# A change to a kernel

A Trainium2 kernel in raw Bass for eight cores. Each change is traced through the code before it is run; then its result is given, and at the end why.

## The inputs

From the reference program:

~~~python
kernel_name = 'mk_cond_resid_d4_seqx_r8_c6db6d'
~~~

The reference program's inputs, by name, type and shape, before any split over the cores:

~~~text
x: float32 [8, 128, 512]
itok_B_1_7: int32 [8]
itok_Bx16_0_63: int32 [8, 16]
itok_B_207_1644: int32 [8]
itok_B_0_2: int32 [8]
pos_BxS: int32 [8, 128]
itok_B_0_7: int32 [8]
mask_BxS_bf1: bool [8, 128]
L0_cond_weight: float32 [512, 512]
L0_cond_bias: float32 [512]
L0_cond_lora_a_weights: float32 [8, 16, 512]
L0_cond_lora_b_weights: float32 [8, 512, 16]
L0_cond_scaling_factors: float32 [8]
L1_cond_Wq: float32 [4096, 512]
L1_cond_Wk: float32 [1024, 512]
L1_cond_Wv: float32 [1024, 512]
L1_cond_Wo: float32 [512, 4096]
L1_cond_q_norm_w: float32 [128]
L1_cond_k_norm_w: float32 [128]
L1_cond_k_cache: float32 [64, 32, 8, 128]
L1_cond_v_cache: float32 [64, 32, 8, 128]
L2_cond_W: float32 [512, 512]
L2_cond_lora_A: float32 [5, 512, 32]
L2_cond_lora_B_w: float32 [512, 32]
L3_cond_wq: float32 [512, 4096]
L3_cond_wk: float32 [512, 1024]
L3_cond_wv: float32 [512, 1024]
L3_cond_wo: float32 [4096, 512]
L3_cond_aq: float32 [8, 512, 16]
L3_cond_bq: float32 [8, 16, 4096]
L3_cond_ak: float32 [8, 512, 16]
L3_cond_bk: float32 [8, 16, 1024]
L3_cond_av: float32 [8, 512, 16]
L3_cond_bv: float32 [8, 16, 1024]
L3_cond_ao: float32 [8, 4096, 16]
L3_cond_bo: float32 [8, 16, 512]
~~~

## The kernel

This version passes the check below. Parts that the changes do not touch are left out, as marked.

~~~python
from contextlib import ExitStack
import numpy as np
import concourse.bass as bass
from concourse import mybir
F32 = mybir.dt.float32
F32R = mybir.dt.float32r
I32 = mybir.dt.int32
U8 = mybir.dt.uint8
ALU = mybir.AluOpType
ACT = mybir.ActivationFunctionType
NCORES = 8
B, S, DM = 8, 128, 512
P = 128
CH = DM // P
HD = 128
HALF = HD // 2
G, HG = 8, 4
QW = HG * HD
KVW = 2 * HD
PW = QW + KVW
PAGES, PSIZE, NPP = 64, 32, 16
CACHE = NPP * PSIZE
CC = CACHE // P
KEYS = CACHE + S
KH = KEYS // 2
NCH = CC + 1
GPG = 2
ADAPTERS0, ADAPTERS2, ADAPTERS3 = 8, 5, 8
RANK0, RANK2, RANK3 = 16, 32, 16
OW = DM + RANK3
OH = OW // 2
BLOCK = 32
STACK = 3 * BLOCK
# ... lines 34 to 40 left out
PI_1 = 6.28125
PI_2 = round((TWO_PI - PI_1) * 2.0**21) / 2.0**21
PI_3 = TWO_PI - PI_1 - PI_2
SIN_MAX = 3.1415925
# ... lines 45 to 50 stand in the diff
class Pair:
    def __init__(self, hi, lo):
        self.hi, self.lo = hi, lo
    def __getitem__(self, key):
        return Pair(self.hi[key], self.lo[key])
class AttentionSems:
    def __init__(self, sem, layer):
        self.q_done = sem(layer + "_q_done")
        self.kv_done = sem(layer + "_kv_done")
        self.q_sb = sem(layer + "_q_sb")
        self.kv_sb = sem(layer + "_kv_sb")
        self.v_hi = sem(layer + "_v_hi")
# ... lines 63 to 99 left out
class DenseSems:
    def __init__(self, sem, layer):
        self.a_in = sem(layer + "_a_in")
        self.a_hi = sem(layer + "_a_hi")
        self.a_split = sem(layer + "_a_split")
        self.b_in = sem(layer + "_b_in")
        self.low_done = sem(layer + "_low_done")
        self.low_sb = sem(layer + "_low_sb")
        self.sum_done = sem(layer + "_sum_done")
        self.x_added = sem(layer + "_x_added")
def build(nc, d, out):
    with ExitStack() as ctx:
# ... lines 112 to 117 left out
        def sem(name):
            return ctx.enter_context(nc.semaphore(name))
        x = sb("x", [P, DM])
        xT = pair("xT", [P, CH, S])
        xT_f = sb("xT_f", [P, CH, S])
        w_in_st = sb("w_in_st", [P, IN_SLOTS, PW])
        w_in = pair("w_in", [P, 2, CH, PW])
        w_out = sb("w_out", [P, OUT_GROUPS, HG, OW])
        kv_st = sb("kv_st", [P, 2, CC, GPG * KVW])
        v = pair("v", [P, 2, NCH, HD])
        kT = pair("kT", [P, KEYS])
        qT = pair("qT", [P, QW])
# ... lines 130 to 140 left out
        mask1 = sb("mask1", [P, KEYS])
# ... lines 142 to 149 left out
        freqs = sb("freqs", [P, 2, HALF])
        ang = probs[:, 0, 0:2 * HALF]
        turns, part = (probs[:, 1, i * 4 * HALF:(i + 1) * 4 * HALF].rearrange("p (k e) -> p k e", k=2) for i in range(2))
        args = probs[:, 3, 0:4 * HALF].rearrange("p (k e) -> p k e", k=2)
        sines = sb("sines", [P, 2, 2, HALF])
        norm_w = sb("norm_w", [P, 4, HALF])
        norm_n = sb("norm_n", [P, 2, HALF])
        key_i = probs[:, 2, 0:CACHE].bitcast(I32)
        key_f = rope_b[:, 0:CACHE]
# ... lines 159 to 161 left out
        a0 = sb("a0", [P, CH * RANK0])
        a2_st = sb("a2_st", [P, CH * RANK2])
        a2 = pair("a2", [P, CH * RANK2])
        a3_st = sb("a3_st", [P, CH * 3 * RANK3])
        a3 = pair("a3", [P, CH, 2 * BLOCK])
        b_dense = sb("b_dense", [RANK2, DM + 1])
        lora_scale = b_dense[0:RANK0, DM:DM + 1]
# ... lines 169 to 171 left out
        b3 = sb("b3", [STACK, 2, PW], F32R)
# ... lines 173 to 179 left out
        tp0, tp1, pq, po = ps("tp0"), ps("tp1"), ps("pq"), ps("po")
        sc = [ps("sc0", 1024), ps("sc1", 1024)]
        kcT_ps, qT_ps, kT_ps1, kT_ps3 = (sc[1][:, 512:1024], sc[1][:, 0:QW], sc[0][:, 512:512 + S],
                                         tp1[:, KVW:KVW + S])
        pkv = tp1[:, 0:KVW]
        o_ps1, o_ps3 = pq[:], sc[1][:, 512:1024]
        po2 = sc[0][:, 512:512 + OH]
        pT_ps = [tp0[:], tp1[:], sc[0][:, 0:512], tp0[:], tp1[:]]
        dense_ps = sc[0][:, 0:DM]
        low3_ps = tp0[0:2 * BLOCK, 0:S]
        flipped = [bank[:, 0:2 * S].rearrange("p (c s) -> p c s", c=2) for bank in (tp0, tp1)]
# ... lines 191 to 196 stand in the diff
        kv_in = [sem("kv_in0"), sem("kv_in1")]
        b3_placed = [sem("b3_placed0"), sem("b3_placed1")]
        b3_in, b3_zeroed, b3_hi_made, b3_split = (sem(n) for n in ("b3_in", "b3_zeroed", "b3_hi_made", "b3_split"))
        a3_in, ao_in, bo_in = (sem(n) for n in ("a3_in", "ao_in", "bo_in"))
# ... lines 201 to 204 left out
        norms_made, a3_zeroed, a3_hi, a3_split = (sem(n) for n in (
            "norms_made", "a3_zeroed", "a3_hi", "a3_split"))
# ... lines 207 to 210 left out
            "final_low", "final_t", "final_sb", "final_sum", "x_final", "out_stored"))
        D0, A1, D2, A3 = DenseSems(sem, "d0"), CachedSems(sem, "a1"), DenseSems(sem, "d2"), AdaptedSems(sem, "a3")
        def out_arrived(m, h):
            return w_out_arrived[m % OUT_GROUPS][h], 16 * (m // OUT_GROUPS + 1)
# ... lines 215 to 222 stand in the diff
            else:
                A, g = (A1, n - WQKV1_AT) if n < W2_AT else (A3, n - WQKV3_AT)
                eng.wait_ge(A.q_done, g + 1)
                eng.wait_ge(A.kv_done, g + 1)
        def split_count(n):
            return n - FIRST_SPLIT + 1
        def wait_in_free(eng, n):
            if n - 2 >= FIRST_SPLIT:
                wait_multiplied(eng, n - 2)
        def in_hi(eng, copy, n, c):
            slot, arrived = in_slot(n, c)
            wait_in_free(eng, n)
            eng.wait_ge(w_in_arrived[slot], arrived)
            w = in_width(n)
            copy(w_in.hi[:, n % 2, c, 0:w], w_in_st[:, slot, 0:w]).then_inc(w_in_hi[c], 1)
        def in_lo(eng, ops, n, c):
            slot, _ = in_slot(n, c)
            eng.wait_ge(w_in_hi[c], split_count(n))
            w = in_width(n)
            ops.tensor_tensor(w_in.lo[:, n % 2, c, 0:w], w_in_st[:, slot, 0:w],
                              w_in.hi[:, n % 2, c, 0:w].bitcast(F32), ALU.subtract)\
               .then_inc(w_in_split[c], 1)
        def wait_out_free(eng, m, h):
            used = m - OUT_GROUPS
            if used >= 0:
                A, g = (A1, used) if used < G else (A3, used - G)
                eng.wait_ge(A.out_done, HG * g + h + 1)
        def three(outp, left, right, start, stop):
            nc.tensor.matmul(outp, left.hi, right.hi, start=start, stop=False)
            nc.tensor.matmul(outp, left.hi, right.lo, start=False, stop=False)
            return nc.tensor.matmul(outp, left.lo, right.hi, start=False, stop=stop)
        def normalise(ops, first, end):
            p = probs[:, first:end, :]
            r = recip[:, first:end].rearrange("p (h o) -> p h o", o=1).to_broadcast([P, end - first, KEYS])
            return ops.tensor_tensor(p, p, r, ALU.mult)
        def o_of(g):
            return roped[:, 0:QW] if g == G - 1 else oT[:]
        def kv_of(g, at, width):
            lo = (g % GPG) * KVW + at
            return kv_st[:, (g // GPG) % 2, :, lo:lo + width]
        def kv_arrived(g):
            return kv_in[(g // GPG) % 2], 16 * CC * (g // GPG // 2 + 1)
        block = ctx.enter_context(nc.Block())
# ... lines 266 to 275 stand in the diff
                    if used >= FIRST_SPLIT:
                        sp.wait_ge(w_in_split[c], split_count(used))
# ... lines 278 to 283 stand in the diff
            def place_b3(g):
                if g >= 2:
                    sp.wait_ge(A3.q_done, g - 1)
                    sp.wait_ge(A3.kv_done, g - 1)
                for i, part in enumerate((b3_lo, b3_hi, b3_hi)):
                    for below, lo, hi in ((0, 0, QW + HD), (RANK3, QW + HD, PW)):
                        at = i * BLOCK + below
# ... lines 291 to 306 stand in the diff
                    sp.wait_ge(b3_split, 1)
                    sp.wait_ge(b3_zeroed, 1)
                    place_b3(0)
                    place_b3(1)
                load_in(WQKV1_AT + g + 4)
                load_out(g + 1)
            load_in(WQKV3_AT + 3)
            for g in range(G - 1):
                if g + 2 < G:
                    place_b3(g + 2)
                if g + 4 < G:
                    load_in(WQKV3_AT + g + 4)
                load_out(G + g + 1)
            for half in range(2):
                at = slice(half * DM // 2, (half + 1) * DM // 2)
                sp.wait_ge(x_final, half + 1)
                sp.dma_start(out[:, at], x[:, at]).then_inc(out_stored, 16)
            sp.wait_ge(out_stored, 32)
        @block.tensor
        def _(pe):
# ... lines 327 to 330 left out
            def keep_warm(n):
                transposes([(po[:, 0:P], ident[:])] * n)
# ... lines 333 to 336 left out
                    transposes([(flipped[half][:, i], x[:, (2 * half + i) * P:(2 * half + i + 1) * P])
                                for i in range(2)]).then_inc(t_done, 1)
            def low_rank(bank, a, cols, last_of):
# ... lines 340 to 353 stand in the diff
            def weigh(bank, n, lo, hi, stop, flips=None, between=None):
                for c in range(CH):
                    if flips is not None:
                        pe.wait_ge(t_hi, 2 * (flips - 2) - 1 + c // 2)
                    pe.wait_ge(w_in_split[c], split_count(n))
                    w = w_in[:, n % 2, c, lo:hi]
                    nc.tensor.matmul(bank, xT.hi[:, c], w.hi, start=(c == 0), stop=False)
                    nc.tensor.matmul(bank, xT.hi[:, c], w.lo, start=False, stop=False)
                if flips is not None:
                    pe.wait_ge(t_lo, 2 * (flips - 2))
                if between is not None:
                    between()
                for c in range(CH):
                    last = nc.tensor.matmul(bank, xT.lo[:, c], w_in.hi[:, n % 2, c, lo:hi],
                                            start=False, stop=stop and c == CH - 1)
                return last
            def dense0():
                def low_ranks():
                    pe.wait_ge(D0.a_in, 16)
                    for c in range(CH):
                        last = nc.tensor.matmul(tp1[0:RANK0, 0:S], a0[:, c * RANK0:(c + 1) * RANK0], xT_f[:, c],
                                                start=(c == 0), stop=(c == CH - 1))
                    last.then_inc(D0.low_done, 1)
                weigh_whole(dense_ps, W0_AT, 0, DM, False, 1, low_ranks)
                pe.wait_ge(D0.b_in, 16)
                pe.wait_ge(bias_in, 16)
                pe.wait_ge(half_made, 1)
                pe.wait_ge(D0.low_sb, 1)
                nc.tensor.matmul(dense_ps, low[0:RANK0 + 1], b_dense[0:RANK0 + 1, 0:DM], start=False, stop=True)\
                    .then_inc(D0.sum_done, 1)
                keep_warm(4)
                flip_x(D0.x_added)
                keep_warm(5)
            def dense2():
# ... lines 388 to 390 left out
                weigh(dense_ps, W2_AT, 0, DM, False, 3, low_ranks)
                pe.wait_ge(D2.b_in, 16)
                pe.wait_ge(D2.low_sb, 1)
                nc.tensor.matmul(dense_ps, low[0:RANK2], b_dense[0:RANK2, 0:DM], start=False, stop=True)\
                    .then_inc(D2.sum_done, 1)
                flip_x(D2.x_added)
                keep_warm(5)
            def attention(A, cached):
                first_in, first_out = (WQKV1_AT, 0) if cached else (WQKV3_AT, G)
                o_ps, kT_ps = (o_ps1, kT_ps1) if cached else (o_ps3, kT_ps3)
# ... lines 401 to 404 left out
                        .then_inc(A.kc_t, 1)
                def project_kv(g):
                    n = first_in + g
# ... lines 408 to 413 stand in the diff
                    if not cached:
                        if g == 0:
                            pe.wait_ge(low3_hi, 5)
                            pe.wait_ge(low3_lo, 2)
# ... lines 418 to 429 stand in the diff
                    if not cached:
                        if g == 0:
                            pe.wait_ge(low3_hi, 3)
                            pe.wait_ge(low3_lo, 1)
                        pe.wait_ge(b3_placed[g % 2], B3_PLACED * (g // 2 + 1))
                        last = nc.tensor.matmul(pq[:], low3[:, 0], b3[:, g % 2, 0:QW], start=False, stop=True)
                    last.then_inc(A.q_done, 1)
                def low_ranks3():
                    pe.wait_ge(a3_split, 2)
                    for c in range(CH):
                        last = three(low3_ps, a3[:, c], xT[:, c], c == 0, c == CH - 1)
                    last.then_inc(low3_done, 1)
                def flip_q(g):
                    pe.wait_ge(A.roped_done, 2 if cached and g == 0 else 2 * g + 1)
                    transposes([(qT_ps[:, h * P:(h + 1) * P], roped[:, h * HD:(h + 1) * HD])
                                for h in range(HG)]).then_inc(A.qk_t, 1)
                def flip_k(g):
                    pe.wait_ge(A.roped_done, 2 * g + 2)
                    if not cached:
                        pe.wait_ge(A.v_hi, g + 1)
                    transposes([(kT_ps, roped[:, QW:QW + HD])]).then_inc(A.qk_t, 1)
                def scores(g, heads):
                    for h in heads:
                        q = qT[:, h * HD:(h + 1) * HD]
                        if cached:
                            if h >= 2:
                                pe.wait_ge(A.masked, HG * g + h - 1)
                            for i, (ql, kr) in enumerate(((q.hi, kT.hi), (q.hi, kT.lo), (q.lo, kT.hi))):
# ... lines 458 to 465 left out
                    if not cached:
                        last.then_inc(A.score_done, 1)
                def project_out(g, heads):
                    banks = ((po[:], 0, DM),) if cached else ((po[:, 0:OH], 0, OH), (po2, OH, OW))
                    m = first_out + g
                    pe.wait_ge(A.o_sb, g + 1)
                    if not cached:
                        pe.wait_ge(A.ao_sb, g + 1)
                    for h in heads:
                        pe.wait_ge(*out_arrived(m, h))
                        for bank, lo, hi in banks:
                            last = nc.tensor.matmul(bank, o_of(g)[:, h * HD:(h + 1) * HD], w_out[:, m % OUT_GROUPS, h, lo:hi],
# ... lines 478 to 484 left out
                def times_v(g, c, chunks):
                    if c == 0:
                        if cached and g > 0:
                            pe.wait_ge(A.q_sb, min(g + 2, G))
                            pe.wait_ge(A.rope_a, min(g + 3, G + 1))
                        if cached:
                            pe.wait_ge(A.vc_lo, g + 1)
                        pe.wait_ge(A.v_lo, g + 1)
                    pe.wait_ge(A.p_lo, chunks * g + c + 1)
                    three(po[:] if cached and g == 0 else o_ps, v[:, g % 2, c if cached else CC], pT[:, c % 3], c == 0, c == chunks - 1)\
                        .then_inc(A.pv_done, 1)
                def step1(g):
                    last = g == G - 1
                    if g == 1:
                        pe.wait_ge(x1_hi, 1)
                        pe.wait_ge(x1_lo, 1)
# ... lines 501 to 511 stand in the diff
                        project_out(g - 1, [0, 1, 2])
                    pe.wait_ge(A.scaled, 2 * g + (1 if last else 2))
                    if last:
# ... lines 515 to 517 left out
                    if not last:
                        pe.wait_ge(A.kv_sb, g + 2)
                        pe.wait_ge(A.v_hi, g + 2)
# ... lines 521 to 537 left out
                def step3(g):
# ... lines 539 to 541 left out
                    if not last:
                        project_q(g + 1)
# ... lines 544 to 546 left out
                    if not last:
                        project_kv(g + 1)
# ... lines 549 to 559 left out
                    times_v(g, 0, 1)
                    if last:
                        project_out(g - 1, [3])
                    if g == 0:
# ... lines 564 to 587 stand in the diff
            dense2()
            attention(A3, False)
            pe.wait_ge(final_low, 1)
            nc.tensor.matmul(tp0[0:RANK3, 0:S], o_low[:], ident[:], start=True, stop=True,
# ... lines 592 to 594 left out
            for half in range(2):
                at = slice(half * DM // 2, (half + 1) * DM // 2)
                nc.tensor.matmul((tp1, pq)[half][:, 0:DM // 2], o_lowT, b_dense[0:RANK3, at], start=True, stop=True)\
                    .then_inc(final_sum, 1)
        @block.scalar
        def _(act):
            def copy(o, i, **kw):
                return nc.scalar.activation(o, i, ACT.Copy, **kw)
            def flip_whole(n):
                for half in range(2):
                    act.wait_ge(t_done, 2 * n - 1 + half)
                    copy(xT_f[:, 2 * half:2 * half + 2], flipped[half]).then_inc(t_f, 1)
            def flip_hi(n):
                for half in range(2):
                    act.wait_ge(t_done, 2 * n - 1 + half)
                    copy(xT.hi[:, 2 * half:2 * half + 2], flipped[half]).then_inc(t_hi, 1)
            def low_of(D, rank, scale):
                act.wait_ge(D.low_done, 1)
                act.wait_ge(half_made, 1)
                copy(low[0:rank], tp1[0:rank, 0:S], scale=scale).then_inc(D.low_sb, 1)
            def take_kv(A, g):
# ... lines 616 to 618 left out
                copy(qkv[:, QW:PW], pkv).then_inc(A.kv_sb, 1)
                copy(v.hi[:, g % 2, CC, :], pkv[:, HD:KVW]).then_inc(A.v_hi, 1)
            def take_q(A, g):
                act.wait_ge(A.q_done, g + 1)
                copy(qkv[:, 0:QW], pq[:]).then_inc(A.q_sb, 1)
            def keys_hi(g):
                act.wait_ge(A1.kc_t, g + 1)
                copy(kT.hi[:, 0:CACHE], kcT_ps).then_inc(A1.kc_hi, 1)
            def values_hi(g):
                act.wait_ge(*kv_arrived(g))
                copy(v.hi[:, g % 2, 0:CC, :], kv_of(g, HD, HD)).then_inc(A1.vc_hi, 1)
            def take_flipped_q(A, g, q):
                act.wait_ge(A.qk_t, 2 * g + 1)
                copy(q, qT_ps).then_inc(A.qk_hi, 1)
            def take_flipped_k(A, g, k, kT_ps):
                act.wait_ge(A.qk_t, 2 * g + 2)
                copy(k, kT_ps).then_inc(A.qk_hi, 1)
# ... lines 636 to 640 left out
            def p_hi(A, g, c, chunks):
                act.wait_ge(A.p_t, chunks * g + c + 1)
                copy(pT.hi[:, c % 3, :], pT_ps[c]).then_inc(A.p_hi, 1)
            def scale_heads(g, heads):
                for h in heads:
                    if h % 2 == 0:
                        act.wait_ge(A1.recip_done, 2 * g + h // 2 + 1)
                    copy(probs[:, h, :], probs[:, h, :], scale=recip[:, h:h + 1]).then_inc(A1.scaled, 1)
            def step1(g):
                last = g == G - 1
                between = g > 0 and not last
                if between:
                    in_hi(act, copy, g + 3, 3)
                exp(A1, g, 0, KEYS)
                exp(A1, g, 1, KEYS)
# ... lines 656 to 662 stand in the diff
                exp(A1, g, 3, KEYS)
                if g == 0:
                    scale_heads(g, range(2))
                if last:
                    scale_heads(g, [2])
# ... lines 668 to 682 stand in the diff
                    split_b3()
                if not last:
                    take_flipped_k(A1, g + 1, kT.hi[:, CACHE:KEYS], kT_ps1)
                if g + 2 < G:
                    in_hi(act, copy, g + 4, 2)
                act.wait_ge(A1.pv_done, NCH * g + NCH)
                copy(o_of(g), po[:] if g == 0 else o_ps1).then_inc(A1.o_sb, 1)
            def split_b3():
                act.wait_ge(b3_in, 16)
                copy(b3_all.hi, b3_st).then_inc(b3_hi_made, 1)
            def step3(g):
# ... lines 694 to 696 left out
                if 0 < g < G - 2:
                    for c in range(2):
                        in_hi(act, copy, WQKV3_AT + g + 2, c)
                if not last:
                    take_q(A3, g + 1)
# ... lines 702 to 707 left out
                if not last:
                    take_flipped_q(A3, g + 1, qT3[:])
                    take_flipped_k(A3, g + 1, kT3[:], kT_ps3)
                if g + 3 < G:
                    in_hi(act, copy, WQKV3_AT + g + 3, 2)
# ... lines 713 to 738 stand in the diff
                in_hi(act, copy, WQKV3_AT, c)
            flip_hi(3)
            low_of(D2, RANK2, LORA_SCALING2)
            flip_hi(4)
            for c in range(2):
                in_hi(act, copy, WQKV3_AT + 1, c)
            act.wait_ge(low3_done, 1)
            copy(low3_hi_q_kv[:], low3_ps).then_inc(low3_hi, 1)
            act.wait_ge(low3_hi, 1)
            for m in range(2):
                hi = low3_hi_q_kv[m * BLOCK:(m + 1) * BLOCK].bitcast(F32)
                for part in range(2):
                    copy(low3[part * BLOCK:(part + 1) * BLOCK, m], hi).then_inc(low3_hi, 1)
            take_q(A3, 0)
            take_kv(A3, 0)
            for c in range(2, CH):
                in_hi(act, copy, WQKV3_AT + 2, c)
            take_flipped_q(A3, 0, qT3[:])
            take_flipped_k(A3, 0, kT3[:], kT_ps3)
            for c in range(2):
                in_hi(act, copy, WQKV3_AT + 2, c)
# ... lines 760 to 762 left out
            copy(o_lowT, tp0[0:RANK3, 0:S]).then_inc(final_sb, 1)
        @block.vector
        def _(dve):
# ... lines 766 to 771 left out
            def lo_part(dst, src, hi_sem, value, lo_sem):
                dve.wait_ge(hi_sem, value)
                vec.tensor_tensor(dst.lo, src, dst.hi.bitcast(F32), ALU.subtract).then_inc(lo_sem, 1)
# ... lines 775 to 777 left out
            def split_a(D, st, dst):
                dve.wait_ge(D.a_in, 16)
                vec.tensor_copy(dst.hi[:], st[:]).then_inc(D.a_hi, 1)
                lo_part(dst[:], st[:], D.a_hi, 1, D.a_split)
            def add_to_x(bank, added):
                for half in range(2):
                    at = slice(half * DM // 2, (half + 1) * DM // 2)
                    vec.tensor_tensor(x[:, at], x[:, at], bank[:, at], ALU.add).then_inc(added, 1)
            def add_sum(D):
                dve.wait_ge(D.sum_done, 1)
                add_to_x(dense_ps, D.x_added)
# ... lines 789 to 796 left out
            def turns_of_angles():
# ... lines 798 to 800 left out
                dve.wait_ge(const_in, 16)
# ... lines 802 to 832 left out
            def cache_mask():
                vec.tensor_scalar(mask1[:, 0:CACHE], key_f, small_f[:, N_ROWS:N_ROWS + 1], MASKED1,
# ... lines 835 to 838 left out
            def keys_lo(g):
                lo_part(kT[:, 0:CACHE], kcT_ps, A1.kc_hi, g + 1, A1.kc_lo)
            def q_lo(g):
                lo_part(qT[:], qT_ps, A1.qk_hi, 2 * g + 1, A1.qk_lo)
            def k_lo(g):
                lo_part(kT[:, CACHE:KEYS], kT_ps1, A1.qk_hi, 2 * g + 2, A1.qk_lo)
            def p_lo(A, g, c, chunks):
                lo_part(pT[:, c % 3, :], pT_ps[c], A.p_hi, chunks * g + c + 1, A.p_lo)
            def product(dst, src, at, table, lo, hi, n, whole=qkv):
                view = lambda t, a: t[:, at:at + n * HD].rearrange("p (h e) -> p h e", e=HD)[:, :, a:a + hi - lo]
                return vec.tensor_tensor(view(dst, lo), view(whole, src),
                                         table[:, :, lo:hi].to_broadcast([P, n, hi - lo]), ALU.mult)
            def norm_sums(g, heads=range(HG + 1)):
                dve.wait_ge(A1.q_sb, g + 1)
                for h in heads:
                    if h == HG:
                        dve.wait_ge(A1.kv_sb, g + 1)
                    head = qkv[:, h * HD:(h + 1) * HD]
                    again = head if h == HG else pq[:, h * HD:(h + 1) * HD]
# ... lines 858 to 865 left out
            def rope_k0():
                dve.wait_ge(A1.kv_sb, 1)
                norm_sum0(HG, qT3[:, 0:HD])
                product(rope_a, 0, QW, cos_k, 0, HD, 1).then_inc(A1.rope_a, 1)
                dve.wait_ge(A1.rope_a, 1)
                dve.wait_ge(A1.rope_b, 1)
                vec.tensor_tensor(roped[:, QW:QW + HD], rope_a[:, QW:QW + HD], rope_b[:, QW:QW + HD], ALU.add)\
                   .then_inc(A1.k_added, 1)
            def rope_q0():
                dve.wait_ge(A1.q_sb, 1)
                product(rope_a, 0, 0, cos_q, 0, HD, HG)
                product(rope_b, 0, 0, sin_q, HALF, HD, HG).then_inc(A1.rope_a, 1)
# ... lines 878 to 883 stand in the diff
                dve.wait_ge(A1.summed, (HG + 1) * (g + 1))
                product(rope_a, 0, 0, cos_q, 0, HD, HG, pq)
                product(rope_a, 0, QW, cos_k, 0, HD, 1).then_inc(A1.rope_a, 1)
# ... lines 887 to 890 left out
            def rope3(g, between=None):
                dve.wait_ge(A3.q_sb, g + 1)
                product(rope_a, 0, 0, cos_3, 0, HD, HG, pq)
                product(rope_b, 0, 0, sin_3, HALF, HD, HG, pq).then_inc(A3.rope_a, 1)
                dve.wait_ge(A3.rope_a, 2 * g + 1)
                dve.wait_ge(A3.rope_b, 2 * g + 1)
                vec.tensor_tensor(roped[:, 0:QW], rope_a[:, 0:QW], rope_b[:, 0:QW], ALU.add)\
                   .then_inc(A3.roped_done, 1)
                if between is not None:
                    between()
                dve.wait_ge(A3.kv_sb, g + 1)
                product(rope_a, 0, QW, cos_3, 0, HD, 1).then_inc(A3.rope_a, 1)
                dve.wait_ge(A3.rope_a, 2 * g + 2)
                dve.wait_ge(A3.rope_b, 2 * g + 2)
                vec.tensor_tensor(roped[:, QW:QW + HD], rope_a[:, QW:QW + HD], rope_b[:, QW:QW + HD], ALU.add)\
# ... lines 906 to 912 left out
                    accum_out=neg_max[:, h:h + 1]).then_inc(A1.masked, 1)
            def step1(g):
                last = g == G - 1
# ... lines 916 to 931 stand in the diff
                normalise(vec, 3 if last else 2, HG).then_inc(A1.norm_done, 1)
                if g == 0:
                    norm_sums(g + 1, range(2))
                    for c in range(2):
# ... lines 936 to 942 left out
                for c in range(2 if g == 0 else 0, NCH):
                    p_lo(A1, g, c, NCH)
                    if c == 4 and not last:
                        q_lo(g + 1)
                    if not last and c == 2:
# ... lines 948 to 955 stand in the diff
                for h in range(HG):
                    vec.tensor_tensor_reduce(
                        out=probs[:, h, 0:S], in0=sc[0][:, h * S:(h + 1) * S], in1=mask3[:], scale=-SCALE,
                        scalar=FMAX, op0=ALU.add, op1=ALU.min, accum_out=neg_max[:, h:h + 1])\
                       .then_inc(A3.masked, 1)
                if g == 0:
                    in_lo(dve, vec, WQKV3_AT + 2, 2)
# ... lines 963 to 966 left out
                vec.tensor_tensor(p, p, recip[:].rearrange("p (h o) -> p h o", o=1).to_broadcast([P, HG, S]),
                                  ALU.mult).then_inc(A3.norm_done, 1)
                if g == 0:
                    rope3(g + 1, lambda: p_lo(A3, g, 0, 1))
                    in_lo(dve, vec, WQKV3_AT + 2, 3)
                elif not last:
                    rope3(g + 1)
                if 0 < g < G - 2:
                    in_lo(dve, vec, WQKV3_AT + g + 2, 2)
                if g > 0:
                    p_lo(A3, g, 0, 1)
                if 0 < g < G - 2:
                    in_lo(dve, vec, WQKV3_AT + g + 2, 3)
            row_numbers()
            turns_of_angles()
            key_numbers()
            for i in range(3):
                less_turns(i)
# ... lines 985 to 995 stand in the diff
            dve.wait_ge(x1_hi, 1)
            vec.tensor_tensor(xT.lo[:], xT_f[:], xT.hi[:].bitcast(F32), ALU.subtract).then_inc(x1_lo, 1)
            token_mask()
# ... lines 999 to 1004 left out
            for c in range(2, CH):
                in_lo(dve, vec, WQKV3_AT, c)
            dve.wait_ge(mask3_made, 2)
            vec.tensor_scalar(mask3[:], mask3[:], -1.0, FMAX, ALU.add, ALU.mult).then_inc(mask3_made, 1)
            add_sum(D2)
            flip_lo(4)
            for c in range(2, CH):
                in_hi(dve, vec.tensor_copy, WQKV3_AT + 1, c)
# ... lines 1013 to 1020 left out
            for c in range(2, CH):
                in_lo(dve, vec, WQKV3_AT + 1, c)
# ... lines 1023 to 1025 left out
            vec.tensor_copy(o_low[:], po2[:, DM - OH:OH]).then_inc(final_low, 1)
            vec.tensor_tensor(x[:, 0:OH], x[:, 0:OH], po[:, 0:OH], ALU.add)
            link(vec.tensor_tensor(x[:, OH:DM], x[:, OH:DM], po2[:, 0:DM - OH], ALU.add))
            for half in range(2):
                at = slice(half * DM // 2, (half + 1) * DM // 2)
                dve.wait_ge(final_sum, half + 1)
                vec.tensor_tensor(x[:, at], x[:, at], (tp1, pq)[half][:, 0:DM // 2], ALU.add).then_inc(x_final, 1)
        @block.gpsimd
        def _(pool):
            gp = nc.gpsimd
            def gather(dst, table, column, parts=P):
                return gp.indirect_dma_start(
                    dst, None, table, bass.IndirectOffsetOnAxis(rows[0:parts, column:column + 1], 0))
            def gather_kv(t, chunks=range(CC)):
                for c in chunks:
                    gather(kv_st[:, t % 2, c], d["kv"], ROW_KV + t * CC + c).then_inc(kv_in[t % 2], 16)
            def sines1():
# ... lines 1043 to 1045 left out
                for t_sin, k in ((sin_q, 0), (sin_k, 1)):
                    gp.tensor_tensor(t_sin[:, 0, 0:HALF], sin1, norm_n[:, k], ALU.mult)
                    ins = gp.tensor_tensor(t_sin[:, 0, HALF:HD], sin1, norm_w[:, 2 * k], ALU.mult)
                ins.then_inc(tables_made, 1)
            def tables3():
# ... lines 1051 to 1054 left out
                gp.tensor_copy(sin_3[:, 0, HALF:HD], sin3).then_inc(tables_made, 1)
            def split_values(g):
                pool.wait_ge(A1.vc_hi, g + 1)
                dst = v[:, g % 2, 0:CC, :]
                gp.tensor_tensor(dst.lo, kv_of(g, HD, HD), dst.hi.bitcast(F32), ALU.subtract).then_inc(A1.vc_lo, 1)
            def split_v(A, g):
                pool.wait_ge(A.v_hi, g + 1)
                dst = v[:, g % 2, CC, :]
                gp.tensor_tensor(dst.lo, qkv[:, QW + HD:PW], dst.hi.bitcast(F32), ALU.subtract).then_inc(A.v_lo, 1)
            def rope_part(at, n, sin, lo, hi):
                src = qkv[:, at:at + n * HD].rearrange("p (h e) -> p h e", e=HD)
# ... lines 1066 to 1068 left out
            def rope0():
                pool.wait_ge(A1.kv_sb, 1)
                rope_part(QW, 1, sin_k, 0, HALF)
                rope_part(QW, 1, sin_k, HALF, HD).then_inc(A1.rope_b, 1)
# ... lines 1073 to 1077 left out
                gp.tensor_tensor(roped[:, QW:QW + HD], roped[:, QW:QW + HD],
                                 rstd[:, 0, HG:HG + 1].to_broadcast([P, HD]), ALU.mult).then_inc(A1.roped_done, 1)
                pool.wait_ge(A1.q_sb, 1)
                rope_part(0, HG, sin_q, 0, HALF).then_inc(A1.rope_b, 1)
                pool.wait_ge(A1.summed, HG + 1)
                gp.tensor_tensor(rstd[:, 0, 0:HG], sumsq[:, 0:HG], neg_half[:, 0:HG], ALU.pow).then_inc(A1.scale_done, 1)
            def rope1(g):
                pool.wait_ge(A1.q_sb, g + 1)
                for at, n, sin in ((0, HG, sin_q), (QW, 1, sin_k)):
                    if n == 1:
                        pool.wait_ge(A1.kv_sb, g + 1)
                    rope_part(at, n, sin, 0, HALF)
                    rope_part(at, n, sin, HALF, HD).then_inc(A1.rope_b, 1)
                pool.wait_ge(A1.summed, (HG + 1) * (g + 1))
                gp.tensor_tensor(rstd[:, g % 2, :], sumsq[:], neg_half[:], ALU.pow).then_inc(A1.scale_done, 1)
                if g > 1:
                    pool.wait_ge(A1.rope_b, 2 * g + 2)
                    pool.wait_ge(A1.rope_a, g + 2)
                    gp.tensor_tensor(roped[:], rope_a[:], rope_b[:], ALU.add).then_inc(A1.roped_done, 1)
                pool.wait_ge(A1.scale_done, g + 1)
                pool.wait_ge(A1.roped_done, 2 * g + 1)
                gp.tensor_tensor(roped[:, QW:QW + HD], roped[:, QW:QW + HD],
                                 rstd[:, g % 2, HG:HG + 1].to_broadcast([P, HD]), ALU.mult).then_inc(A1.roped_done, 1)
            def rope3(g):
                pool.wait_ge(A3.q_sb, g + 1)
                rope_part(0, HG, sin_3, 0, HALF).then_inc(A3.rope_b, 1)
                pool.wait_ge(A3.kv_sb, g + 1)
                rope_part(QW, 1, sin_3, 0, HALF)
                rope_part(QW, 1, sin_3, HALF, HD).then_inc(A3.rope_b, 1)
            def step1(g):
                last = g == G - 1
                if last:
                    pool.wait_ge(A1.recip_done, 2 * g + 1)
                    normalise(gp, 0, 2).then_inc(A1.pool_scaled, 1)
# ... lines 1112 to 1114 left out
                if not last:
                    for c in range(2):
                        in_lo(pool, gp, g + 3, c)
# ... lines 1118 to 1124 left out
                if g == G - 2:
                    pool.wait_ge(A1.kc_t, G)
                    pool.wait_ge(A1.vc_lo, G)
                    gather(b3_st, d["b3"], ROW_A3).then_inc(b3_in, 16)
            def split_b3():
                pool.wait_ge(b3_hi_made, 1)
                gp.tensor_tensor(b3_all.lo, b3_st, b3_hi, ALU.subtract).then_inc(b3_split, 1)
            def place_ao(g):
                used = g - OUT_GROUPS
                if used >= 0:
                    pool.wait_ge(A3.out_done, HG * (used + 1))
                gp.tensor_copy(w_out[:, (G + g) % OUT_GROUPS, :, DM:OW],
                               ao_st[:, g].rearrange("p (h r) -> p h r", r=RANK3)).then_inc(A3.ao_sb, 1)
            def step3(g):
                last = g == G - 1
                if 0 < g < G - 2:
                    in_lo(pool, gp, WQKV3_AT + g + 2, 0)
# ... lines 1142 to 1146 left out
                if 0 < g < G - 2:
                    in_lo(pool, gp, WQKV3_AT + g + 2, 1)
            def split_a3():
                pool.wait_ge(a3_in, 16)
                pool.wait_ge(a3_zeroed, 2)
                src = a3_st[:].rearrange("p (c k) -> p c k", c=CH)
                places = ((slice(0, RANK3), slice(0, RANK3)), (slice(BLOCK, 2 * BLOCK), slice(RANK3, 3 * RANK3)))
                for to, at in places:
                    gp.tensor_copy(a3.hi[:, :, to], src[:, :, at]).then_inc(a3_hi, 1)
                pool.wait_ge(a3_hi, 2)
                for to, at in places:
                    gp.tensor_tensor(a3.lo[:, :, to], src[:, :, at], a3.hi[:, :, to].bitcast(F32), ALU.subtract)\
                      .then_inc(a3_split, 1)
            gp.memset(ident[:], 0.0).then_inc(ident_made, 1)
            pool.wait_ge(ident_made, 1)
            gp.affine_select(out=ident[:], in_=ident[:], compare_op=ALU.not_equal, fill=1.0, base=0,
                             pattern=[[-1, P]], channel_multiplier=1).then_inc(ident_made, 1)
            gp.memset(low[:], 1.0)
            gp.memset(neg_half[:], -0.5).then_inc(half_made, 1)
            gp.memset(mask1[:, CACHE:KEYS], 0.0).then_inc(masks_made, 1)
            pool.wait_ge(half_made, 1)
            gp.iota(key_i, pattern=[[1, CACHE]], base=0, channel_multiplier=0).then_inc(keys_made, 1)
# ... lines 1169 to 1178 stand in the diff
            rope0()
            split_v(A1, 0)
            split_values(0)
# ... lines 1182 to 1187 stand in the diff
                if g == 5:
                    gather(ao_st[:].rearrange("p g w -> p (g w)"), d["ao3"], ROW_A3).then_inc(ao_in, 16)
                    tables3()
                    pool.wait_ge(mask3_made, 1)
                    gp.affine_select(out=mask3[:], in_=mask3[:], compare_op=ALU.is_ge, fill=0.0, base=0,
# ... lines 1193 to 1198 left out
            for c in range(2):
                in_lo(pool, gp, WQKV3_AT, c)
            pool.wait_ge(D2.sum_done, 1)
            gather(b_dense[0:RANK3, 0:DM], d["bo3"], ROW_BO3, RANK3).then_inc(bo_in, 16)
            for c in range(2):
                in_lo(pool, gp, WQKV3_AT + 1, c)
# ... lines 1205 to 1207 left out
            for c in range(2):
                in_lo(pool, gp, WQKV3_AT + 2, c)
            for g in range(G):
                step3(g)
def kernel(**inputs):
# ... lines 1213 to 1216 left out
    def w_rows(w):
        return w.reshape(CH, P, -1).transpose(1, 0, 2)
    def qkv_groups(wq, wk, wv):
        parts = [w.reshape(CH, P, G, -1).transpose(2, 1, 0, 3) for w in (wq, wk, wv)]
        return np.concatenate(parts, axis=3)
    def o_groups(w):
        return w.reshape(G, HG, HD, DM).transpose(0, 2, 1, 3)
    def a_tables(t):
        return t.reshape(t.shape[0], CH, P, -1).transpose(0, 2, 1, 3).reshape(t.shape[0] * P, -1)
    half = np.arange(HALF, dtype=np.float32)
    freqs = np.stack([
        np.float32(1.0) / np.float32(10000.0) ** (np.float32(2) * half / np.float32(HD)),
        np.float32(500000.0) ** (-half / np.float32(HALF))]).astype(np.float32)
    lane = np.arange(P)
    fixed = np.zeros((P, 2 * N_ROWS + 1), np.float32)
    for column, stride, offset in ((ROW_A0, P, lane), (ROW_B0, RANK0, lane % RANK0),
# ... lines 1233 to 1241 left out
    b3 = [a[k].reshape(ADAPTERS3, RANK3, G, -1).transpose(0, 2, 1, 3)
# ... lines 1243 to 1289 left out
~~~

## The check

Each version is built for the chip and then run in the instruction-level simulator with its race detector on. The run must end, and the outputs must be finite and agree with the reference within bounds. A version can fail by a data race, a semaphore race, a deadlock, NaN or inf, wrong values, a read of memory that it has not written, or a refusal by the build. The simulator fills memory that was never written with NaN and refuses most reads of bytes that still belong to an earlier tile.

## Change 1, to the kernel above

~~~diff
--- before.py
+++ after.py
@@ -45,6 +45,7 @@
 ROUND = 1.5 * 2.0**23
 W0_AT, WQKV1_AT, W2_AT, WQKV3_AT = 0, 1, 1 + G, 2 + G
 IN_SLOTS, OUT_GROUPS = 8, 3
+W0_HOME = OUT_GROUPS - 1
 FIRST_SPLIT = WQKV1_AT + 2
 ROW_A0, ROW_B0, ROW_A2, ROW_A3, ROW_BO3, ROW_KV = range(6)
 N_ROWS = ROW_KV + CC * G // GPG
@@ -191,6 +192,7 @@
         small_in, fixed_in, x_in, const_in, attn_in = (sem(n) for n in (
             "small_in", "fixed_in", "x_in", "const_in", "attn_in"))
         bias_in, norms_in = sem("bias_in"), sem("norms_in")
+        w0_in = [sem(f"w0_in{c}") for c in range(CH)]
         w_in_arrived = [sem(f"w_in_arrived{i}") for i in range(IN_SLOTS)]
         w_out_arrived = [[sem(f"w_out_arrived{i}_{h}") for h in range(HG)] for i in range(OUT_GROUPS)]
         w_in_hi, w_in_split = ([sem(f"{n}{c}") for c in range(CH)] for n in ("w_in_hi", "w_in_split"))
@@ -215,8 +217,13 @@
         def in_width(n):
             return DM if n in (W0_AT, W2_AT) else PW
         def in_slot(n, c):
-            k = n * CH + c
+            k = (n - WQKV1_AT) * CH + c
             return k % IN_SLOTS, 16 * (k // IN_SLOTS + 1)
+        def whole(n, c, lo, hi):
+            if n == W0_AT:
+                return w_out[:, W0_HOME, c, lo:hi], w0_in[c], 16
+            slot, arrived = in_slot(n, c)
+            return w_in_st[:, slot, lo:hi], w_in_arrived[slot], arrived
         def wait_multiplied(eng, n):
             if n in (W0_AT, W2_AT):
                 eng.wait_ge((D0 if n == W0_AT else D2).sum_done, 1)
@@ -266,10 +273,10 @@
         @block.sync
         def _(sp):
             def load_in(n):
-                src = (d["w0"] if n == W0_AT else d["w2"] if n == W2_AT else
+                src = (d["w2"] if n == W2_AT else
                        d["wqkv1"][n - WQKV1_AT] if n < W2_AT else d["wqkv3"][n - WQKV3_AT])
                 used = n - IN_SLOTS // CH
-                if 0 <= used < FIRST_SPLIT:
+                if WQKV1_AT <= used < FIRST_SPLIT:
                     wait_multiplied(sp, used)
                 for c in range(CH):
                     slot, _ = in_slot(n, c)
@@ -278,6 +285,8 @@
                     sp.dma_start(w_in_st[:, slot, 0:in_width(n)], src[:, c]).then_inc(w_in_arrived[slot], 16)
             def load_out(m):
                 src = d["wo1"][m] if m < G else d["wo3"][m - G]
+                if m == W0_HOME:
+                    sp.wait_ge(D0.sum_done, 1)
                 for h in range(HG):
                     wait_out_free(sp, m, h)
                     sp.dma_start(w_out[:, m % OUT_GROUPS, h, 0:DM], src[:, h]).then_inc(out_arrived(m, h)[0], 16)
@@ -291,16 +300,18 @@
                         sp.dma_start(b3[at:at + RANK3, g % 2, lo:hi].bitcast(F32),
                                      part[g * RANK3:(g + 1) * RANK3, lo:hi]).then_inc(b3_placed[g % 2], 16)
             sp.dma_start(small[:], d["small"]).then_inc(small_in, 16)
-            load_in(W0_AT)
+            sp.dma_start(freqs[:], d["freqs"].to_broadcast([P, 2, HALF])).then_inc(const_in, 16)
+            for c in range(CH):
+                sp.dma_start(w_out[:, W0_HOME, c, 0:DM], d["w0"][:, c]).then_inc(w0_in[c], 16)
             sp.dma_start(b_dense[RANK0:RANK0 + 1, 0:DM], d["bias"]).then_inc(bias_in, 16)
             sp.dma_start(norm_w[:], d["norms"].to_broadcast([P, 4, HALF])).then_inc(norms_in, 16)
-            sp.wait_ge(D0.a_in, 16)
+            sp.wait_ge(a3_zeroed, 1)
             load_in(WQKV1_AT)
             load_in(WQKV1_AT + 1)
             sp.dma_start(b_dense[0:RANK2, 0:DM], d["b2"]).then_inc(D2.b_in, 16)
             sp.dma_start(attn_u8[:], d["attn"].to_broadcast([P, S])).then_inc(attn_in, 16)
+            load_in(WQKV1_AT + 2)
             load_out(0)
-            load_in(WQKV1_AT + 2)
             load_in(WQKV1_AT + 3)
             for g in range(G):
                 if g == G - 1:
@@ -340,14 +351,13 @@
                 for c in range(CH):
                     last = three(bank, a[:, cols(c)], xT[:, c], c == 0, c == CH - 1)
                 last.then_inc(last_of, 1)
-            def weigh_whole(bank, n, lo, hi, stop, flips=None, between=None):
-                for c in range(CH):
-                    slot, arrived = in_slot(n, c)
+            def weigh_whole(bank, n, lo, hi, stop, flips=None, between=None, chunks=range(CH)):
+                for c in chunks:
+                    w, arrived, value = whole(n, c, lo, hi)
                     if flips is not None:
                         pe.wait_ge(t_f, 2 * flips - 1 + c // 2)
-                    pe.wait_ge(w_in_arrived[slot], arrived)
-                    last = nc.tensor.matmul(bank, xT_f[:, c], w_in_st[:, slot, lo:hi], start=(c == 0),
-                                            stop=stop and c == CH - 1)
+                    pe.wait_ge(arrived, value)
+                    last = nc.tensor.matmul(bank, xT_f[:, c], w, start=(c == 0), stop=stop and c == CH - 1)
                     if c == CH - 2 and between is not None:
                         between()
                 return last
@@ -408,6 +418,9 @@
                     if n < FIRST_SPLIT:
                         if g == 0:
                             pe.wait_ge(t_f, 4)
+                        else:
+                            pe.wait_ge(A.kv_sb, g)
+                            pe.wait_ge(A.v_hi, g)
                         last = weigh_whole(pkv, n, QW, PW, True)
                     else:
                         last = weigh(pkv, n, QW, PW, cached)
@@ -418,12 +431,16 @@
                         pe.wait_ge(b3_placed[g % 2], B3_PLACED * (g // 2 + 1))
                         last = nc.tensor.matmul(pkv, low3[:, 1], b3[:, g % 2, QW:PW], start=False, stop=True)
                     last.then_inc(A.kv_done, 1)
-                def project_q(g):
+                def project_q(g, chunks=range(CH)):
                     if cached and g >= 2:
                         pe.wait_ge(A.o_sb, g - 1)
                     n = first_in + g
                     if n < FIRST_SPLIT:
-                        last = weigh_whole(pq[:], n, 0, QW, True)
+                        if g > 0:
+                            pe.wait_ge(A.q_sb, g)
+                        last = weigh_whole(pq[:], n, 0, QW, True, chunks=chunks)
+                        if CH - 1 not in chunks:
+                            return
                     else:
                         last = weigh(pq[:], n, 0, QW, cached, 4 if n == WQKV3_AT else None,
                                      low_ranks3 if n == WQKV3_AT else None)
@@ -501,11 +518,12 @@
                     pe.wait_ge(A.qk_lo, 2 * g + 2)
                     pe.wait_ge(A.kc_lo, g + 1)
                     scores(g, [0, 1])
-                    if not last:
+                    if 0 < g and not last:
                         project_kv(g + 1)
                     scores(g, [2, 3])
+                    if 0 < g and not last:
+                        project_q(g + 1)
                     if not last:
-                        project_q(g + 1)
                         pe.wait_ge(A.masked, HG * g + HG)
                         flip_cached(g + 1)
                     if g >= 1:
@@ -564,24 +582,28 @@
                         flip_k(g + 1)
                 if cached:
                     project_kv(0)
+                    project_q(0)
                     flip_cached(0)
-                    project_q(0)
-                    keep_warm(16)
+                    project_kv(1)
+                    project_q(1, range(CH // 2))
                 else:
                     project_q(0)
                     project_kv(0)
                     keep_warm(6)
                 flip_q(0)
                 flip_k(0)
-                keep_warm(12 if cached else 4)
+                if cached:
+                    project_q(1, range(CH // 2, CH))
+                else:
+                    keep_warm(4)
                 for g in range(G):
                     (step1 if cached else step3)(g)
                 project_out(G - 1, range(HG))
             pe.wait_ge(ident_made, 2)
-            keep_warm(14)
+            keep_warm(36)
             pe.wait_ge(x_in, 16)
             flip_x(None)
-            keep_warm(24)
+            keep_warm(5)
             dense0()
             attention(A1, True)
             flip_x(A1.x_added)
@@ -656,7 +678,7 @@
                 if not last:
                     take_kv(A1, g + 1)
                 if g == 0:
-                    in_hi(act, copy, g + 3, 3)
+                    in_hi(act, copy, g + 3, 2)
                 if 0 < g and not last:
                     scale_heads(g, range(2))
                 exp(A1, g, 2, KEYS)
@@ -668,15 +690,15 @@
                 if not last:
                     take_q(A1, g + 1)
                     keys_hi(g + 1)
-                if between:
+                if not last:
                     in_hi(act, copy, g + 3, 0)
                     in_hi(act, copy, g + 3, 1)
                 for c in range(NCH):
                     p_hi(A1, g, c, NCH)
                     if c == 4 and not last:
                         take_flipped_q(A1, g + 1, qT.hi[:])
-                    if g == 0 and c in (1, 3):
-                        in_hi(act, copy, g + 3, c // 2)
+                    if g == 0 and c == 1:
+                        in_hi(act, copy, g + 3, 3)
                     if c == 2 and not last:
                         values_hi(g + 1)
                 if last:
@@ -713,26 +735,24 @@
                     in_hi(act, copy, WQKV3_AT + g + 3, 3)
                 act.wait_ge(A3.pv_done, g + 1)
                 copy(o_of(g), o_ps3).then_inc(A3.o_sb, 1)
+            act.dma_start(x[:], d["x"]).then_inc(x_in, 16)
             act.dma_start(fixed[:], d["fixed"]).then_inc(fixed_in, 16)
-            act.dma_start(x[:], d["x"]).then_inc(x_in, 16)
-            act.dma_start(freqs[:], d["freqs"].to_broadcast([P, 2, HALF])).then_inc(const_in, 16)
             flip_whole(1)
+            act.wait_ge(D0.b_in, 16)
+            low_of(D0, RANK0, lora_scale)
             act.wait_ge(args_made, 1)
             nc.scalar.activation(sines[:].rearrange("p k l e -> p k (l e)"), args, ACT.Sin).then_inc(sines_made, 1)
             act.wait_ge(half_made, 1)
             nc.scalar.activation(warm[:], neg_half[:, 0:1], ACT.Exp)
-            act.wait_ge(D0.b_in, 16)
-            low_of(D0, RANK0, lora_scale)
             flip_whole(2)
             take_kv(A1, 0)
+            take_q(A1, 0)
             keys_hi(0)
+            values_hi(0)
+            take_flipped_q(A1, 0, qT.hi[:])
+            take_flipped_k(A1, 0, kT.hi[:, CACHE:KEYS], kT_ps1)
             act.wait_ge(t_f, 4)
             copy(xT.hi[:], xT_f[:]).then_inc(x1_hi, 1)
-            values_hi(0)
-            take_q(A1, 0)
-            take_flipped_q(A1, 0, qT.hi[:])
-            take_flipped_k(A1, 0, kT.hi[:, CACHE:KEYS], kT_ps1)
-            in_hi(act, copy, WQKV1_AT + 2, 2)
             for g in range(G):
                 step1(g)
             for c in range(CH):
@@ -878,6 +898,7 @@
                 dve.wait_ge(A1.rope_a, 2)
                 dve.wait_ge(A1.rope_b, 2)
                 vec.tensor_tensor(roped[:, 0:QW], rope_a[:, 0:QW], rope_b[:, 0:QW], ALU.add).then_inc(A1.roped_done, 1)
+                keys_lo(0)
                 for h in range(HG):
                     norm_sum0(h, oT[:, h * HD:(h + 1) * HD])
             def rope1(g):
@@ -916,16 +937,12 @@
                 dve.wait_ge(A1.scale_done, g + 1)
                 least1(g, 0)
                 least1(g, 1)
-                if g == 0:
-                    in_lo(dve, vec, g + 3, 2)
                 dve.wait_ge(A1.exp_done, HG * g + 2)
                 vec.reciprocal(recip[:, 0:2], denom[:, 0:2]).then_inc(A1.recip_done, 1)
                 least1(g, 2)
                 least1(g, 3)
-                if 0 < g and not last:
+                if not last:
                     in_lo(dve, vec, g + 3, 2)
-                if g == 0:
-                    in_lo(dve, vec, g + 3, 3)
                 dve.wait_ge(A1.exp_done, HG * g + HG)
                 vec.reciprocal(recip[:, 2:HG], denom[:, 2:HG]).then_inc(A1.recip_done, 1)
                 dve.wait_ge(A1.recip_done, 2 * g + 2)
@@ -948,8 +965,7 @@
                         keys_lo(g + 1)
                 if not last:
                     k_lo(g + 1)
-                    if g > 0:
-                        in_lo(dve, vec, g + 3, 3)
+                    in_lo(dve, vec, g + 3, 3)
             def step3(g):
                 last = g == G - 1
                 dve.wait_ge(A3.score_done, g + 1)
@@ -985,11 +1001,10 @@
             sine_arguments()
             cache_mask()
             norm_weights()
+            add_sum(D0)
             tables()
             dve.wait_ge(cosines_made, 1)
-            add_sum(D0)
             rope_k0()
-            keys_lo(0)
             rope_q0()
             q_lo(0)
             k_lo(0)
@@ -1169,10 +1184,9 @@
             pool.wait_ge(rows_made, 1)
             gather(a0[:], d["a0"], ROW_A0).then_inc(D0.a_in, 16)
             gather(b_dense[0:RANK0], d["b0"], ROW_B0, RANK0).then_inc(D0.b_in, 16)
+            gp.memset(a3.hi[:].bitcast(F32), 0.0).then_inc(a3_zeroed, 1)
             gather_kv(0)
-            for t in (a3.hi, a3.lo):
-                gp.memset(t[:].bitcast(F32), 0.0).then_inc(a3_zeroed, 1)
-            gp.memset(b3[:].bitcast(F32), 0.0).then_inc(b3_zeroed, 1)
+            gp.memset(a3.lo[:].bitcast(F32), 0.0).then_inc(a3_zeroed, 1)
             sines1()
             pool.wait_ge(tables_made, 1)
             pool.wait_ge(masks_made, 2)
@@ -1182,6 +1196,8 @@
             gather_kv(1)
             for g in range(G):
                 step1(g)
+                if g == 1:
+                    gp.memset(b3[:].bitcast(F32), 0.0).then_inc(b3_zeroed, 1)
                 if g == 4:
                     gather(a2_st[:], d["a2"], ROW_A2).then_inc(D2.a_in, 16)
                     gather(a3_st[:], d["a3"], ROW_A3).then_inc(a3_in, 16)
~~~

### Trace

1. Hunks in order.
- `W0_HOME = 2`; new semaphores `w0_in[0..3]`.
- `in_slot` is rebased to `(n - WQKV1_AT) * CH + c`; `whole` reads W0 from `w_out[:, 2, c]`.
- `load_in`: the guard becomes `WQKV1_AT <= used < FIRST_SPLIT`.
- `load_out(2)` waits on `D0.sum_done`.
- sync head: `freqs` arrives here, W0 goes into `w_out`, `a_in` wait becomes `a3_zeroed >= 1`, `load_in(3)` moves ahead of `load_out(0)`.
- PE: `weigh_whole` takes `chunks`; group 1 K/V goes into `tp1` and group 1 Q into `pq`, both before the loop; warm-up counts change.
- ScalarE: x DMA first, `low_of(D0)` before Sin, `take_q(0)` earlier, `x1_hi` later, splits of n=3 moved.
- VectorE: `add_sum(D0)` before `tables`, `keys_lo(0)` inside `rope_q0`, `in_lo` calls moved.
- GpSimd: `a3.hi` memset before `gather_kv(0)`, `b3` memset after step1(1).

2. Slots. n=1, c=0..3 gives k=0..3, slots 0..3, value 16. n=2 gives slots 4..7, value 16. n=3 gives k=8..11, slots 0..3, value 32. `load_in(3)` has used=1 and waits `A1.q_done >= 1` and `A1.kv_done >= 1`, so both reads of n=1 are over. `load_in(4)` has used=2 and waits for both to reach 2. `load_in(5)` has used=3 and waits `w_in_split[c] >= 1`. A late one, `load_in(11)`, has used=9 and waits for `split_count(9)` = 7. The staging slots are reused safely.

3. W0's home. Is `w_out[:, 2]` overwritten while dense0 reads it? Its next writer is `load_out(2)`, reached with g=1 in the sync loop, and `if m == W0_HOME: sp.wait_ge(D0.sum_done, 1)` stands in front. The `D0.sum_done` matmul follows all W0 matmuls, and MATMULs complete in program order. `w0_in[c]` has one increment of 16 each. Closed.

4. Waits that went with the removed guard. For n=2, used = 2 - 2 = 0. Before, `0 <= used < FIRST_SPLIT` held and `wait_multiplied(sp, 0)` ran `eng.wait_ge((D0 ...).sum_done, 1)`. Now `1 <= 0` is false, so `load_in(2)` waits for nothing. For its own slots 4..7 that is right, since W0 no longer lives in the ring. What stood behind that wait on the same queue? The next line is:
`sp.dma_start(b_dense[0:RANK2, 0:DM], d["b2"]).then_inc(D2.b_in, 16)`.
It writes rows 0..31, columns 0..511 of `b_dense`. Dense0 has three other users of those bytes: `gather(b_dense[0:RANK0], d["b0"], ...)` writes rows 0..15 (increments `D0.b_in`), `sp.dma_start(b_dense[RANK0:RANK0 + 1, 0:DM], d["bias"])` writes row 16, and `nc.tensor.matmul(dense_ps, low[0:RANK0 + 1], b_dense[0:RANK0 + 1, 0:DM], ...)` reads rows 0..16.

5. Does any remaining sync wait order the b2 write after that matmul? The sync stream is: `small`, `freqs`, four W0 chunks, bias, norms, `wait a3_zeroed >= 1`, eight weight chunks for n=1 and n=2, then b2. `a3_zeroed` is incremented by `gp.memset(a3.hi...)`, which GpSimd runs after it has issued the a0 and b0 gathers. Nothing between the b0 gather and that memset waits for `D0.b_in`, so the memset's completion says nothing about the gather's landing, and nothing about the matmul. The first wait tied to PE progress is inside `load_in(WQKV1_AT + 2)`, which is issued after b2. Being on the same queue as the bias DMA gives no help: the Trainium skill's page on DMA says two DMAs of one queue are not ordered in their writes, and only the completion semaphore orders them. Sync never waits on `bias_in`.

6. Consequence. The b2 write is unordered with the bias write on row 16, with the b0 gather on rows 0..15, and with PE's read in dense0. PE waits `D0.b_in`, `bias_in`, `half_made` and `D0.low_sb`, none of which involves b2; sync does not wait for PE. These are pairs of accesses to the same SBUF bytes with no path in either direction, so a detector meets them on every schedule. If b2 lands early, dense0 also multiplies wrong rows. Column 512 (`lora_scale`) is untouched by b2.

7. Deadlock from the new PE order? `project_kv(1)` waits `kv_sb >= 1` and `v_hi >= 1`; `project_q(1)` waits `q_sb >= 1`. ScalarE runs `take_kv(A1, 0)` and `take_q(A1, 0)` first, needing only `kv_done` and `q_done` of 1, given before. `keys_lo(0)` in `rope_q0` waits `kc_hi >= 1`, from `keys_hi(0)` after `flip_cached(0)`. `flip_q(0)` waits `roped_done >= 2`, whose increments come before `keys_lo(0)`. `load_in(4)` waits for `q_done` 2, which depends on no later sync DMA. No cycle is visible.

8. PSUM. The `pq` group opens with c=0 `start`, is interrupted by flips into `sc[1][:, 0:512]` and `sc[0][:, 512:640]`, and resumes at c=2 without `start`. Those are other banks, so its has_written bits survive. Group 0's attention output goes to `po`, leaving `pq` intact. `norm_sum0` is left out, so whether it reads `pq` is not judged.

9. Splits of n=3. ScalarE makes hi of chunks 2, 0, 1, 3; GpSimd does lo of 0 and 1; VectorE lo of 2 and 3. Each `w_in_hi[c]` reaches 1 before its reader passes. ScalarE then makes hi of n=4 chunk 2 at the end of step1(0), into the other half of `w_in`. Counts agree.

10. Zeroing. `a3_zeroed` still reaches 2 for `split_a3`. `b3` is zeroed after step1(1), and sync waits `b3_zeroed` in iteration G-1 before `place_b3(0)`. Both are sound. Dense0 on ScalarE and VectorE closes too: Sin's `args_made` comes from VectorE before `add_sum(D0)`.

11. Weighing. The one fault is certain on every schedule: the implicit `D0.sum_done` wait that protected `b_dense` vanished with W0's move out of the ring. Wrong values are only a possible later symptom. The forecast is a data race on `b_dense`, between the b2 DMA and dense0's loads and matmul.

Verdict before the run: it fails with a data race (chance of passing: 4 in 100).

### Result

The version failed with a data race.

~~~text
RaceCondition: Single-core race (core 0)
WRITE(b_dense) without proper synchronization with prior op WRITE(b_dense) that updates bias_in to 16, but this WRITE only waited on bias_in >= 0. Both are SDMA packets (numbered per (queue, engine) ring, over the whole run, in the order their producers registered them): prior is packets on HWDGE queue of SP (qSPDynamicHW) engines 0 (#6 on engine 0); current is packets on HWDGE queue of SP (qSPDynamicHW) engines 0,1,2,3,4,5,6,7,8,9,10,11,12,13,14,15 (#16 on engine 0): the two DMAs spray these bytes over their engines differently (or the simulator does not know which engine moves which byte of  [cut]
Prior Instruction I-58 :  SP DMACopy out=[dt.float32@b_dense_set+8208:[[513, 1], [1, 512]]] in=[dt.float32@in_bias_set:[[512, 1], [1, 512]]] queue=qSPDynamicHW mode=Copy oob_is_err=True cce_op=AluOpType.bypass single_packet=False ant_dge_precooked=True  update:S[bias_in]+=16
Current Instruction I-69 :  SP DMACopy out=[dt.float32@b_dense_set:[[513, 32], [1, 512]]] in=[dt.float32@in_b2_set:[[512, 32], [1, 512]]] queue=qSPDynamicHW mode=Copy oob_is_err=True cce_op=AluOpType.bypass single_packet=False ant_dge_precooked=True  update:S[d2_b_in]+=16
~~~

## Trying a fix

Steps 4 to 6 found this. The current I-69 is the b2 DMA; the prior I-58 is the bias DMA, whose `bias_in` of 16 sync never awaits. A `D0.sum_done` wait before b2 also covers the b0 gather and PE's read; waiting for `bias_in` alone would not.

~~~diff
--- before.py
+++ after.py
@@ -309,4 +309,5 @@
             load_in(WQKV1_AT)
             load_in(WQKV1_AT + 1)
+            sp.wait_ge(D0.sum_done, 1)
             sp.dma_start(b_dense[0:RANK2, 0:DM], d["b2"]).then_inc(D2.b_in, 16)
             sp.dma_start(attn_u8[:], d["attn"].to_broadcast([P, S])).then_inc(attn_in, 16)
~~~

PE waits for `D0.b_in` and `bias_in` before the matmul that raises `D0.sum_done`, so the new wait puts both loads and the read before b2. Everything dense0 needs from sync is issued earlier, and the next `load_in` waits for later PE work anyway, so no deadlock should follow. The remaining risk is a second fault that this race hid, in left-out lines around the earlier `pq` and `tp1` projections. Chance of passing: 84 in 100.

The patched version passed the check.

The pass confirms that the wait removes the reported race, that no deadlock follows and that no hidden fault showed in this check; the patched version was not run on a chip. It cures the fault: PE's last dense0 matmul now precedes the b2 load. It gives up only the early issue of b2 and of the `attn` load behind it, which the kernel before the change did not have either.

## Why change 1 failed

Before the change `load_in` for n=2, with used = 0, waited for `D0.sum_done`, and b2 stood behind it on the sync stream. The rule, from the Trainium skill's page on DMA: one queue does not order two DMAs' writes; a wait for completion does. Here `D0.sum_done` carries it through PE's own waits. Nothing keeps b2 from landing on a chip before dense0 reads those rows; no chip run is shown.

The trace in hindsight. Steps 4 and 5 decided it, and they hold: used = 0 fails the new guard, and b2 stands before the first sync wait tied to PE progress. The failing run confirms the pair of bias and b2; it does not name the gather and matmul pairs of step 6. The patched version supports steps 2, 3, 7, 9 and 10 under the simulator, since the lines they read stay. Step 8 left open whether `norm_sum0` reads `pq`, its lines being left out; the pass reports no such conflict. Step 10 took the place of `args_made` from left-out lines, and step 7 rested partly on unprinted parts of `rope0`.

To carry over. When a change drops or narrows a wait, as when a buffer moves out of a ring, list every later access that relied on it, on that engine's stream and on engines that wait for its later increments or DMAs. For shared bytes, check each write against the earlier writers and readers of the same bytes, and each read against the earlier writers; in PSUM, check each access also against other engines' accesses, reads included, to the same bank and quadrant; an access that another wait still orders after these is safe from such a race.
